# A change to a kernel

A Trainium2 kernel in raw Bass. Each change is traced through the code before it is run; then its result is given, and at the end why.

## The inputs

From the reference program:

~~~python
kernel_name = 'mk_prb_d2_jaxref_r8_a8e5d1'
~~~

The reference program's inputs, by name, type and shape:

~~~text
L0_attn_x: float32 [4, 256, 256]
L0_attn_w_qkv: float32 [256, 6144]
L0_attn_w_gates: float32 [256, 16]
L0_attn_w_out: float32 [2048, 256]
L0_ffn_router_weight: float32 [16, 256]
L0_ffn_e_bias: float32 [16]
L0_ffn_w_up: float32 [16, 256, 128]
L0_ffn_w_down: float32 [16, 128, 256]
L0_ffn_shared_up: float32 [256, 512]
L0_ffn_shared_down: float32 [512, 256]
L1_attn_Wq: float32 [2048, 256]
L1_attn_Wk: float32 [2048, 256]
L1_attn_Wv: float32 [2048, 256]
L1_attn_Wo: float32 [256, 2048]
L1_ffn_router_w: float32 [8, 256]
L1_ffn_gate_w: float32 [8, 704, 256]
L1_ffn_up_w: float32 [8, 704, 256]
L1_ffn_down_w: float32 [8, 256, 704]
~~~

## The kernel

This version passes the check below. Parts that the changes do not touch are left out, as marked.

~~~python
from contextlib import ExitStack
import concourse.bass as bass
from concourse import mybir
F32 = mybir.dt.float32
F32R = mybir.dt.float32r
U32 = mybir.dt.uint32
ALU = mybir.AluOpType
ACT = mybir.ActivationFunctionType
X_AXIS = mybir.AxisListType.X
P = 128
D = 256
KC = D // P
SEQS = 4
TILES = 8
TOK = TILES * P
HALF = TOK // 2
HEADS = 16
PAIRS = HEADS // 2
E0, SHARED, E1 = 16, 4, 8
UNITS = E0 + SHARED
FULL, TAIL = 5, 64
CH = FULL + 1
ROWS = 2 * P
SLOTS = 2 * TOK // ROWS + E1 - 1
JOBS = CH // 2
JOB_COLS = [2 * KC * 2 * P] * (JOBS - 1) + [KC * 2 * P + KC * P]
JOB_AT = [sum(JOB_COLS[:k]) for k in range(JOBS)]
GU = FULL * KC * 2 * P + KC * P
CAP = 50.0
SCALE = float(P) ** -0.5
CLIP = 1024.0
NEG = -1e30
EPS = 1e-5
def bass_two_layers(nc, x_d, const_d, alibi_d, qk_d, v_d, o_d, router_d, up_d, down_d, gu_d, down1_d,
                    route_d, sorted_d, outputs_d, out_d):
    with ExitStack() as ctx:
        def sb(name, shape, dt=F32):
            return ctx.enter_context(nc.sbuf_tensor(name, shape, dt))
        def sem(name):
            return ctx.enter_context(nc.semaphore(name))
        H1 = 2 * 2 * CH * HALF
        parts = sb("parts", [P, H1 + 2 * GU + 2 * CH * D], F32R)
        def region(at, *dims):
            n = 1
            for d in dims:
                n *= d
            names = " ".join(f"a{i}" for i in range(len(dims)))
            sizes = {f"a{i}": d for i, d in enumerate(dims)}
            return parts[:, at:at + n].rearrange(f"p ({names}) -> p {names}", **sizes)
        qk_w = region(0, 2, 2, KC, 2 * P)
        v_w = region(2048, 2, KC, 2 * P)
        h0_p = region(3072, 2, 2, TOK)
        z_p = region(7168, 2, 2, TOK)
        o_w = region(11264, 2, 2, D)
        h1_p = region(0, 2, 2, CH, ROWS)
        gu_w = region(H1, 2, GU)
        down1_w = region(H1 + 2 * GU, 2, CH, D)
        up_w = region(H1, 2, 2, KC, P)
        down_w = region(H1 + 1024, 2, 2, D)
        xn_t = sb("xn_t", [P, 2, KC, TOK], F32R)
        xs_t = xn_t[:, :, :, :].rearrange("p a b c -> p (a b c)")[:, 0:4 * KC * ROWS].rearrange(
            "p (a b c d) -> p a b c d", a=2, b=2, c=KC)
        router_w = sb("router_w", [P, 2, KC, 32], F32R)
        x_sb = sb("x_sb", [P, TILES, D])
# ... lines 65 to 67 left out
        y_back = qk[:, :, :, :].rearrange("p a b t -> p (a b t)").rearrange(
            "p (t c d) -> p t c d", t=TILES, c=2)
# ... lines 70 to 81 left out
        down1_raw = sb("down1_raw", [P, CH * D])
# ... lines 83 to 100 left out
        zeros = gu_raw[:, GU - D:GU]
# ... lines 102 to 126 left out
        weight = small[:, 2, 0:2 * TILES].rearrange("p (c t) -> p c t", c=2)
        groups = sb("groups", [P, TILES, 4])
        choice = sb("choice", [P, TILES, 16])
# ... lines 130 to 135 left out
        psum = ctx.enter_context(nc.psum_tensor("psum", [P, 8, 512], F32))
# ... lines 137 to 146 left out
        route_loaded, zeros_set, zeros_stored = sem("route_loaded"), sem("zeros_set"), sem("zeros_stored")
        selection_ready, placed, placed_read = sem("selection_ready"), sem("placed"), sem("placed_read")
        rows_ready, sorted_rows = sem("rows_ready"), sem("sorted_rows")
        xs_loaded = [sem(f"xs_loaded{s}") for s in range(2)]
        xs_turned, xs_hi, xs_split = sem("xs_turned"), sem("xs_hi"), sem("xs_split")
        y_copied, y_stored = sem("y_copied"), [sem(f"y_stored{s}") for s in range(2)]
        y_loaded = [sem(f"y_loaded{t}") for t in range(TILES)]
        qk_w_hi, qk_w_split = sem("qk_w_hi"), sem("qk_w_split")
        v_w_hi, v_w_split = sem("v_w_hi"), sem("v_w_split")
        o_w_hi, o_w_split = sem("o_w_hi"), sem("o_w_split")
        up_w_hi, up_w_split = sem("up_w_hi"), sem("up_w_split")
        down_w_hi, down_w_split = sem("down_w_hi"), sem("down_w_split")
        gu_w_hi, gu_w_split = sem("gu_w_hi"), sem("gu_w_split")
        down1_w_hi, down1_w_split = sem("down1_w_hi"), sem("down1_w_split")
# ... lines 161 to 177 left out
        gu_done, silu_done, mul_done, hid1_hi, hid1_split = (sem("gu_done"), sem("silu_done"), sem("mul_done"),
                                                             sem("hid1_hi"), sem("hid1_split"))
        down1_done, final = sem("down1_done"), sem("final")
# ... lines 181 to 185 left out
        def _(sp):
# ... lines 187 to 190 left out
            for L in range(2):
                W = 32 if L == 0 else E1
                def load_qk(h, s):
                    sp.dma_start(qk_raw[:, s, :], qk_d[L][h]).then_inc(qk_loaded[s], 16)
                def load_v(p):
                    sp.dma_start(v_raw[:, :], v_d[L][p]).then_inc(v_loaded, 16)
                def load_o(p):
                    sp.dma_start(o_raw[:, :], o_d[L][p]).then_inc(o_loaded, 16)
                def load_alibi(h, s):
                    sp.dma_start(alibi[:, s, :], alibi_d[h]).then_inc(alibi_loaded[s], 16)
# ... lines 201 to 212 left out
                if L == 0:
                    for u in range(2):
                        sp.dma_start(up_raw[:, u, :], up_d[u]).then_inc(up_loaded[u], 16)
                        sp.dma_start(down_raw[:, u, :], down_d[u]).then_inc(down_loaded[u], 16)
                    sp.dma_start(gu_raw[:, TILES * D:TILES * D + 2 * P + 16], route_d).then_inc(route_loaded, 16)
                    sp.wait_ge(zeros_set, 1)
                    with sp.Fori(0, SLOTS * 2) as i:
                        sp.dma_start(sorted_d[bass.ds(i * P, P), :], zeros).then_inc(zeros_stored, 16)
                def next_pair(p, first=False):
                    sp.wait_ge(qk_w_split, 2 * p + (L * HEADS + 1))
                    load_qk(2 * p + 2, 0)
                    sp.wait_ge(v_w_split, p + (L * PAIRS + 1))
                    load_v(p + 1)
                    sp.wait_ge(qk_w_split, 2 * p + (L * HEADS + 2))
                    load_qk(2 * p + 3, 1)
                    if not first:
                        sp.wait_ge(o_w_split, p + L * PAIRS)
                        load_o(p)
                    if L == 1:
                        sp.wait_ge(max_ready, 16 * p + 8)
                        load_alibi(2 * p + 2, 0)
                        sp.wait_ge(max_ready, 16 * p + 16)
                        load_alibi(2 * p + 3, 1)
# ... lines 236 to 247 left out
                else:
                    def load_rows(s, parity):
                        for i in range(2):
                            sp.dma_start(xs[:, parity, i, :],
                                         sorted_d[bass.ds(s * ROWS + i * P, P), :]).then_inc(xs_loaded[parity], 16)
                    def store_outputs(s, parity):
                        sp.wait_ge(y_copied, s + 1)
                        for i in range(2):
                            sp.dma_start(outputs_d[bass.ds(s * ROWS + i * P, P), :],
                                         y_out[:, parity, i, :]).then_inc(y_stored[parity], 16)
                    sp.wait_ge(sorted_rows, 16 * 2 * TILES)
                    for s in range(2):
# ... lines 260 to 265 left out
                            sp.wait_ge(xs_turned, 2 * i + (r + 2))
                            load_rows(2 * i + (r + 3), 1 - r)
                            store_outputs(2 * i + r, r)
                    for s in range(SLOTS - 3, SLOTS):
                        store_outputs(s, s % 2)
            for j in range(4):
                sp.wait_ge(final, 2 * j + 2)
                sp.dma_start(out_d[:, 2 * j:2 * j + 2, :], x_sb[:, 2 * j:2 * j + 2, :]).then_inc(stored, 16)
            sp.wait_ge(stored, 64)
        @block.tensor
        def _(pe):
            def product(out, w, x, first, last):
                nc.tensor.matmul(out, w[1], x[0], start=first, stop=False)
                nc.tensor.matmul(out, w[0], x[1], start=False, stop=False)
                return nc.tensor.matmul(out, w[0], x[0], start=False, stop=last)
            def xn_half(kc, half):
                return tuple(xn_t[:, i, kc, half * HALF:(half + 1) * HALF] for i in range(2))
            def xn_tile(kc, t):
                return tuple(xn_t[:, i, kc, t * P:(t + 1) * P] for i in range(2))
            def turn_xn(L, half):
                if L == 0 and half == 0:
                    pe.wait_ge(const_loaded, 16)
                pe.wait_ge(xn_ready, TILES * L + 4 * half + 4)
                for kc in range(KC):
                    for t in range(4):
                        last = nc.tensor.transpose(psum[:, 2 + 2 * half + kc, t * P:(t + 1) * P],
                                                   xn[L][:, 4 * half + t, kc * P:(kc + 1) * P], ident)
                    last.then_inc(xn_turned, 1)
            def router(L, half):
                W = 32 if L == 0 else E1
                if half == 0:
                    pe.wait_ge(router_split, L + 1)
                for t in range(4 * half, 4 * half + 4):
                    for kc in range(KC):
                        last = product(psum[:, 6, t * W:(t + 1) * W], xn_tile(kc, t),
                                       (router_w[:, 0, kc, 0:W], router_w[:, 1, kc, 0:W]), kc == 0, kc == KC - 1)
                if half == 1:
                    last.then_inc(logits_done, 1)
# ... lines 304 to 361 left out
            def turn_probs(head, first, b):
                pe.wait_ge(probs_ready, 4 * head + (b + 1))
                if not (first and b < 2):
                    pe.wait_ge(turned_copied, 4 * head + (b - 1))
                for c in range(3):
                    last = nc.tensor.transpose(psum[:, prt_bank[b % 2], c * P:(c + 1) * P],
                                               pr[:, b, c * P:(c + 1) * P], ident)
                last.then_inc(turned, 1)
# ... lines 370 to 434 left out
            def attend_last(L):
                for b in range(SEQS):
                    attend(L * HEADS + HEADS - 1, L * PAIRS + PAIRS - 1, 1, b, False)
            def up(u, s, first):
                pe.wait_ge(up_w_split, u + 1)
                for half in range(2):
                    if not first:
                        pe.wait_ge(relu_done, 2 * u + (half - 3))
                    for kc in range(KC):
                        w = tuple(up_w[:, s, i, kc, :] for i in range(2))
                        last = product(psum[:, up_bank[2 * s + half], :], w, xn_half(kc, half), kc == 0, kc == KC - 1)
                    last.then_inc(up_done, 1)
# ... lines 447 to 456 left out
            def down(u, s, first):
                pe.wait_ge(down_w_split, u + 1)
                for j in range(4):
                    down_two(u, s, j, 4 * u + j, first)
            def turn_rows(s, parity, bank):
                pe.wait_ge(xs_loaded[parity], 16 * s + (32 - 16 * parity))
                if isinstance(s, int) and s == 0:
                    pe.wait_ge(scores_read, 8 * HEADS)
                if not (isinstance(s, int) and s < 3):
                    pe.wait_ge(xs_split, s - 1)
                for kc in range(KC):
                    for i in range(2):
                        last = nc.tensor.transpose(psum[:, bank, kc * ROWS + i * P:kc * ROWS + (i + 1) * P],
                                                   xs[:, parity, i, kc * P:(kc + 1) * P], ident)
                last.then_inc(xs_turned, 1)
            def gate_up(s, parity, k):
                n = JOBS * s + k
                bank = 2 * ((JOBS * parity + k) % 2)
                if k == 0:
                    pe.wait_ge(xs_split, s + 1)
                pe.wait_ge(gu_w_split, n + 1)
                if not (isinstance(s, int) and JOBS * s + k < 2):
                    pe.wait_ge(mul_done, n - 1)
                for c in (2 * k, 2 * k + 1):
                    parts_of = 2 if c < FULL else 1
                    for g in range(parts_of):
                        for kc in range(KC):
                            col = c * KC * 2 * P + kc * parts_of * P + g * P
                            last = product(psum[:, up_bank[bank + c % 2], g * ROWS:(g + 1) * ROWS],
                                           (gu_w[:, 0, col:col + P], gu_w[:, 1, col:col + P]),
                                           (xs_t[:, parity, 0, kc, :], xs_t[:, parity, 1, kc, :]),
                                           kc == 0, kc == KC - 1)
                last.then_inc(gu_done, 1)
            def down1(s, parity):
                pe.wait_ge(down1_w_split, s + 1)
                pe.wait_ge(hid1_split, JOBS * s + JOBS)
                if not (isinstance(s, int) and s < 2):
                    pe.wait_ge(y_copied, s - 1)
                for i in range(2):
                    for c in range(CH):
                        h = tuple(h1_p[:, parity, part, c, i * P:(i + 1) * P] for part in range(2))
                        w = tuple(down1_w[:, part, c, :] for part in range(2))
                        last = product(psum[:, down_bank[parity], i * D:(i + 1) * D], h, w, c == 0, c == CH - 1)
                last.then_inc(down1_done, 1)
            def slot(s, parity, more=True):
                gate_up(s, parity, 0)
                if more:
                    turn_rows(s + 1, 1 - parity, 7 - parity)
                gate_up(s, parity, 1)
                down1(s - 1, 1 - parity)
                gate_up(s, parity, 2)
            for L in range(2):
                before = None if L == 0 else (o_added, 4 * PAIRS - 1)
                for half in range(2):
# ... lines 511 to 540 left out
                else:
# ... lines 542 to 547 left out
                    gate_up(0, 0, 2)
                    pe.wait_ge(pad_zero, 2)
                    slot(1, 1)
                    with pe.Fori(1, (SLOTS - 1) // 2) as i:
                        slot(2 * i, 0)
                        slot(2 * i + 1, 1)
                    slot(SLOTS - 1, 0, more=False)
                    down1(SLOTS - 1, 0)
        @block.scalar
        def _(act):
            def hi_part(dst, src):
                return nc.scalar.activation(dst, src, ACT.Copy)
            def split_router(L):
                W = 32 if L == 0 else E1
                act.wait_ge(router_loaded, 16 * (L + 1))
                if L == 1:
                    act.wait_ge(logits_done, 1)
                hi_part(router_w[:, 0, :, 0:W], router_raw[:, :, 0:W]).then_inc(router_hi, 1)
            def split_qk(L, p, s, old):
                head = 2 * p + (L * HEADS + s)
                act.wait_ge(qk_loaded[s], 16 * p + 16 * (L * PAIRS + 1))
                if old:
                    act.wait_ge(qk_done, 4 * head - 4)
                hi_part(qk_w[:, s, 0, :, :].rearrange("p a b -> p (a b)"), qk_raw[:, s, :]).then_inc(qk_w_hi, 1)
            def split_v(L, p, old):
                pair = p + L * PAIRS
                act.wait_ge(v_loaded, 16 * pair + 16)
                if old:
                    act.wait_ge(v_done, 4 * pair)
                hi_part(v_w[:, 0, :, :].rearrange("p a b -> p (a b)"), v_raw[:, :]).then_inc(v_w_hi, 1)
            def split_o(L, p, old):
                pair = p + L * PAIRS
                act.wait_ge(o_loaded, 16 * pair + 16)
                if old:
                    act.wait_ge(o_done, 4 * pair)
                hi_part(o_w[:, 0, :, :].rearrange("p a b -> p (a b)"), o_raw[:, :]).then_inc(o_w_hi, 1)
            def split_up(u, s, old):
                act.wait_ge(up_loaded[s], 8 * u + (16 - 8 * s))
                if old:
                    act.wait_ge(up_done, 2 * u - 2)
                hi_part(up_w[:, s, 0, :, :].rearrange("p a b -> p (a b)"), up_raw[:, s, :]).then_inc(up_w_hi, 1)
            def split_down(u, s, old):
                act.wait_ge(down_loaded[s], 8 * u + (16 - 8 * s))
                if old:
                    act.wait_ge(down_done, 4 * u - 4)
                hi_part(down_w[:, s, 0, :], down_raw[:, s, :]).then_inc(down_w_hi, 1)
            def split_gu(s, k):
                act.wait_ge(gu_loaded[k], 16 * s + 16)
                if not (isinstance(s, int) and s == 0):
                    act.wait_ge(gu_done, JOBS * s + (k - JOBS + 1))
                cols = slice(JOB_AT[k], JOB_AT[k] + JOB_COLS[k])
                hi_part(gu_w[:, 0, cols], gu_raw[:, cols]).then_inc(gu_w_hi, 1)
            def split_down1(s):
                act.wait_ge(down1_loaded, 16 * s + 16)
                if not (isinstance(s, int) and s == 0):
                    act.wait_ge(down1_done, s)
                hi_part(down1_w[:, 0, :, :].rearrange("p a b -> p (a b)"), down1_raw[:, :]).then_inc(down1_w_hi, 1)
            def take_rows(s, parity, bank):
                act.wait_ge(xs_turned, s + 1)
                hi_part(xs_t[:, parity, 0, :, :].rearrange("p c r -> p (c r)"), psum[:, bank, :]).then_inc(xs_hi, 1)
            def copy_turned(head, b):
                act.wait_ge(turned, 4 * head + (b + 1))
                nc.scalar.activation(pr_t[:, b, :], psum[:, prt_bank[b % 2], 0:3 * P],
                                     ACT.Copy).then_inc(turned_copied, 1)
            def softcap(head):
                for b in range(SEQS):
                    act.wait_ge(scores_done, 4 * head + (b + 1))
                    nc.scalar.activation(sc[:, b, :], psum[:, score_bank[b % 2], 0:3 * P], ACT.Tanh,
                                         scale=SCALE / CAP).then_inc(scores_read, 1)
# ... lines 617 to 629 left out
            def take_z(head, pair, s, old):
                for j in range(2):
                    act.wait_ge(z_done, 2 * head + (j + 1))
                    if old and s == 0 and j == 0:
                        act.wait_ge(o_done, 4 * pair)
                    hi_part(z_p[:, s, 0, j * HALF:(j + 1) * HALF], psum[:, z_bank[j], :]).then_inc(z_hi, 1)
            def copy_v(pair, j):
                act.wait_ge(v_done, 4 * pair + (j + 1))
                nc.scalar.activation(v_sb[:, 2 * j:2 * j + 2, :].rearrange("p a b -> p (a b)"),
                                     psum[:, proj_bank[j % 2], :], ACT.Copy).then_inc(v_copied, 1)
            def copy_qk(head, s, turning=None, jobs=range(4)):
                for j in jobs:
                    if turning is not None:
                        copy_turned(turning, j)
                    act.wait_ge(qk_done, 4 * head + (j + 1))
                    nc.scalar.activation(qk[:, s, j % 2, (j // 2) * HALF:(j // 2 + 1) * HALF],
                                         psum[:, proj_bank[j % 2], :], ACT.Copy).then_inc(qk_copied, 1)
            def pair_steps(L, p, first=False, last=False):
                pair = p + L * PAIRS
                def weights0():
                    if not last:
                        split_qk(L, p + 1, 0, True)
                    if not first:
                        split_o(L, p - 1, not (isinstance(p, int) and p == 1))
                def weights1():
                    if not last:
                        split_qk(L, p + 1, 1, True)
                        split_v(L, p + 1, True)
# ... lines 658 to 711 left out
            def unit(u, s, up_old, down_old, more=True):
                if more:
                    split_up(u + 1, 1 - s, up_old)
                act.wait_ge(hid_split, 2 * u)
                hidden(u, s)
                split_down(u, s, down_old)
            def silu(s, parity, k):
                n, at = JOBS * s + k, (JOBS * parity + k) % 2
                act.wait_ge(gu_done, n + 1)
                if not (isinstance(s, int) and JOBS * s + k < 2):
                    act.wait_ge(mul_done, n - 1)
                nc.scalar.activation(gate1[:, at, :, :], psum[:, 2 * at:2 * at + 2, 0:ROWS],
                                     ACT.Silu).then_inc(silu_done, 1)
            def take_hidden(s, parity, k):
                act.wait_ge(mul_done, JOBS * s + (k + 1))
                at = (JOBS * parity + k) % 2
                if k < JOBS - 1:
                    last = hi_part(h1_p[:, parity, 0, 2 * k:2 * k + 2, :], hid1[:, at, :, :])
                else:
                    hi_part(h1_p[:, parity, 0, 2 * k, :], hid1[:, at, 0, :])
                    last = hi_part(h1_p[0:TAIL, parity, 0, FULL, :], hid1[0:TAIL, at, 1, :])
                last.then_inc(hid1_hi, 1)
            def copy_outputs(s, parity):
                act.wait_ge(down1_done, s + 1)
                if not (isinstance(s, int) and s < 2):
                    act.wait_ge(y_stored[parity], 16 * s - 16 * parity)
                nc.scalar.activation(y_out[:, parity, :, :].rearrange("p i d -> p (i d)"),
                                     psum[:, down_bank[parity], :], ACT.Copy).then_inc(y_copied, 1)
            def slot(s, parity, more=True):
                silu(s, parity, 0)
                take_hidden(s - 1, 1 - parity, 2)
                if more:
                    split_gu(s + 1, 0)
                    take_rows(s + 1, 1 - parity, 7 - parity)
                silu(s, parity, 1)
                take_hidden(s, parity, 0)
                if more:
                    split_gu(s + 1, 1)
                copy_outputs(s - 1, 1 - parity)
                silu(s, parity, 2)
                take_hidden(s, parity, 1)
                split_down1(s)
                if more:
                    split_gu(s + 1, 2)
            for L in range(2):
                end = L * HEADS + HEADS - 1
                for half in range(2):
                    act.wait_ge(var_ready, 2 * L + half + 1)
                    tiles = slice(4 * half, 4 * half + 4)
                    nc.scalar.activation(std[:, tiles], var_eps[:, tiles], ACT.Sqrt).then_inc(std_ready, 1)
# ... lines 762 to 792 left out
                else:
# ... lines 794 to 802 left out
                    split_down1(0)
                    split_gu(1, 2)
                    slot(1, 1)
                    with act.Fori(1, (SLOTS - 1) // 2) as i:
                        slot(2 * i, 0)
                        slot(2 * i + 1, 1)
                    slot(SLOTS - 1, 0, more=False)
                    take_hidden(SLOTS - 1, 0, 2)
                    copy_outputs(SLOTS - 1, 0)
        @block.gpsimd
        def _(pool):
            def mask(head, b):
                pool.wait_ge(scores_read, 4 * head + (b + 1))
                blocks = sc[:, b, :].rearrange("p (c k) -> p c k", c=3)[:, 0:3:2, :]
                nc.gpsimd.tensor_tensor(blocks, blocks, future.unsqueeze(1).to_broadcast([P, 2, P]),
                                        ALU.add).then_inc(masked, 1)
            nc.gpsimd.memset(zeros, 0.0).then_inc(zeros_set, 1)
            pool.wait_ge(const_loaded, 16)
            with pool.Fori(0, HEADS) as head:
                for b in range(SEQS):
                    mask(head, b)
            pool.wait_ge(rows_ready, 1)
            pool.wait_ge(zeros_stored, 16 * 2 * SLOTS)
            pool.wait_ge(xn_ready, 2 * TILES)
            for t in range(TILES):
                for choice_no in range(2):
                    nc.gpsimd.indirect_dma_start(sorted_d, bass.IndirectOffsetOnAxis(token_row[:, choice_no, t:t + 1], 0),
                                                 xn[1][:, t, :], None).then_inc(sorted_rows, 16)
                    pool.wait_ge(sorted_rows, 32 * t + (16 * choice_no + 16))
            def gather_gu(s):
                for k in range(JOBS):
                    if s > 0:
                        pool.wait_ge(gu_w_split, JOBS * (s - 1) + k + 1)
                    nc.gpsimd.indirect_dma_start(gu_raw[:, JOB_AT[k]:JOB_AT[k] + JOB_COLS[k]], None, gu_d[k],
                                                 bass.IndirectOffsetOnAxis(weight_row[:, s:s + 1], 0)
                                                 ).then_inc(gu_loaded[k], 16)
            def gather_down(s):
                if s > 0:
                    pool.wait_ge(down1_w_split, s)
                nc.gpsimd.indirect_dma_start(down1_raw[:, :], None, down1_d,
                                             bass.IndirectOffsetOnAxis(weight_row[:, s:s + 1], 0)
                                             ).then_inc(down1_loaded, 16)
            gather_gu(0)
            gather_down(0)
            pool.wait_ge(qk_done, 8 * HEADS)
            for parity in range(2):
                nc.gpsimd.memset(h1_p[TAIL:P, parity, :, FULL, :].bitcast(F32), 0.0).then_inc(pad_zero, 1)
            gather_gu(1)
            for s in range(2, SLOTS):
                gather_gu(s)
                gather_down(s - 1)
            gather_down(SLOTS - 1)
            for parity in range(2):
                pool.wait_ge(y_stored[parity], 32 * ((SLOTS + 1 - parity) // 2))
            for t in range(TILES):
                for choice_no in range(2):
                    nc.gpsimd.indirect_dma_start(y_back[:, t, choice_no, :], None, outputs_d,
                                                 bass.IndirectOffsetOnAxis(token_row[:, choice_no, t:t + 1], 0)
                                                 ).then_inc(y_loaded[t], 16)
        @block.vector
        def _(dve):
            links = [0]
            def link(ins):
                links[0] += 1
                ins.then_inc(dve_chain, 1)
                dve.wait_ge(dve_chain, links[0])
            def lo_part(dst, src, hi):
                return nc.vector.tensor_tensor(dst, src, hi.bitcast(F32), ALU.subtract)
            def split_router(L):
                W = 32 if L == 0 else E1
                dve.wait_ge(router_hi, L + 1)
                lo_part(router_w[:, 1, :, 0:W], router_raw[:, :, 0:W], router_w[:, 0, :, 0:W]).then_inc(router_split, 1)
            def split_qk(L, p, s):
                head = 2 * p + (L * HEADS + s)
                dve.wait_ge(qk_w_hi, head + 1)
                lo_part(qk_w[:, s, 1, :, :].rearrange("p a b -> p (a b)"), qk_raw[:, s, :],
                        qk_w[:, s, 0, :, :].rearrange("p a b -> p (a b)")).then_inc(qk_w_split, 1)
            def split_v(L, p):
                dve.wait_ge(v_w_hi, p + (L * PAIRS + 1))
                lo_part(v_w[:, 1, :, :].rearrange("p a b -> p (a b)"), v_raw[:, :],
                        v_w[:, 0, :, :].rearrange("p a b -> p (a b)")).then_inc(v_w_split, 1)
            def split_o(L, p):
                dve.wait_ge(o_w_hi, p + (L * PAIRS + 1))
                lo_part(o_w[:, 1, :, :].rearrange("p a b -> p (a b)"), o_raw[:, :],
                        o_w[:, 0, :, :].rearrange("p a b -> p (a b)")).then_inc(o_w_split, 1)
            def split_up(u, s):
                dve.wait_ge(up_w_hi, u + 1)
                lo_part(up_w[:, s, 1, :, :].rearrange("p a b -> p (a b)"), up_raw[:, s, :],
                        up_w[:, s, 0, :, :].rearrange("p a b -> p (a b)")).then_inc(up_w_split, 1)
            def split_down(u, s):
                dve.wait_ge(down_w_hi, u + 1)
                lo_part(down_w[:, s, 1, :], down_raw[:, s, :], down_w[:, s, 0, :]).then_inc(down_w_split, 1)
            def split_gu(s, k):
                dve.wait_ge(gu_w_hi, JOBS * s + (k + 1))
                cols = slice(JOB_AT[k], JOB_AT[k] + JOB_COLS[k])
                lo_part(gu_w[:, 1, cols], gu_raw[:, cols], gu_w[:, 0, cols]).then_inc(gu_w_split, 1)
            def split_down1(s):
                dve.wait_ge(down1_w_hi, s + 1)
                lo_part(down1_w[:, 1, :, :].rearrange("p a b -> p (a b)"), down1_raw[:, :],
                        down1_w[:, 0, :, :].rearrange("p a b -> p (a b)")).then_inc(down1_w_split, 1)
            def take_rows(s, parity, bank):
                dve.wait_ge(xs_hi, s + 1)
                lo_part(xs_t[:, parity, 1, :, :].rearrange("p c r -> p (c r)"), psum[:, bank, :],
                        xs_t[:, parity, 0, :, :].rearrange("p c r -> p (c r)")).then_inc(xs_split, 1)
            def variances(L, half):
                tiles = range(4 * half, 4 * half + 4)
                if L == 0:
                    dve.wait_ge(x_loaded[half], 16)
                for t in tiles:
                    if L == 1 and t % 2 == 0:
                        dve.wait_ge(y_added, 4 * (UNITS - 2) + last_jobs.index((UNITS - 1, t // 2)) + 1)
                    last = nc.vector.bn_stats(stats[:, t, :], x_sb[:, t, :])
                link(last)
                for t in tiles:
                    last = nc.vector.bn_aggr(mean_var[:, t, :], stats[:, t, :])
                link(last)
                four = slice(4 * half, 4 * half + 4)
                nc.vector.tensor_scalar(var_eps[:, four], mean_var[:, four, 1], EPS, None,
                                        ALU.add).then_inc(var_ready, 1)
# ... lines 922 to 933 left out
            def split_xn(L, half):
                for kc in range(KC):
                    dve.wait_ge(xn_hi, 4 * L + 2 * half + kc + 1)
                    cols = slice(half * HALF, (half + 1) * HALF)
                    lo_part(xn_t[:, 1, kc, cols], psum[:, 2 + 2 * half + kc, :],
                            xn_t[:, 0, kc, cols]).then_inc(xn_split, 1)
# ... lines 940 to 950 left out
            def router_scores(L):
                W = 32 if L == 0 else E1
# ... lines 953 to 992 left out
            def choose0_rank(t):
                rank_of(choice[:, t:t + 4, :], E0, 4, beats, ties, tri16, rank[:, t:t + 4, :])
            def choose0_weights():
                prob = sig[:, :, 0:E0]
                link(nc.vector.tensor_scalar(rank[:, :, :], rank[:, :, :], 2.0, None, ALU.is_lt))
                link(nc.vector.tensor_tensor(rank[:, :, :], rank[:, :, :], prob, ALU.mult))
                link(nc.vector.tensor_reduce(per_tile[:, 0, :], rank[:, :, :], X_AXIS, ALU.add))
                link(nc.vector.tensor_scalar(per_tile[:, 0, :], per_tile[:, 0, :], 1e-20, None, ALU.add))
                link(nc.vector.reciprocal(per_tile[:, 1, :], per_tile[:, 0, :]))
                link(nc.vector.tensor_tensor(coef[:, :, 0:E0], rank[:, :, :],
                                             per_tile[:, 1, :].unsqueeze(2).to_broadcast([P, TILES, E0]), ALU.mult))
            def choose1():
                rank_of(sig[:, :, 0:E1], E1, TILES, beats1, ties1, tri8, rank[:, :, 0:E1])
                chosen = selected.rearrange("p (t e) -> p t e", e=E1)
                nc.vector.tensor_scalar(chosen, rank[:, :, 0:E1], 2.0, None, ALU.is_lt).then_inc(selection_ready, 1)
                dve.wait_ge(selection_ready, 1)
                link(nc.vector.tensor_tensor(coef[:, :, 0:E1], chosen, sig[:, :, 0:E1], ALU.mult))
            def read_places():
                dve.wait_ge(placed, 1)
                n = TILES * E1
                dve.wait_ge(zeros_stored, 16 * 2 * SLOTS)
                nc.vector.tensor_copy(position, psum[:, score_bank[1], 0:n])
                nc.vector.tensor_copy(count, psum[:, score_bank[1], n:n + E1]).then_inc(placed_read, 1)
                dve.wait_ge(placed_read, 1)
            def choose_rows():
                link(nc.vector.tensor_scalar(used, count, 0.5, None, ALU.is_gt))
                for k in range(1, TOK // ROWS):
# ... lines 1020 to 1050 left out
            def clip_scores(head):
                for b in range(SEQS):
                    dve.wait_ge(scores_done, 4 * head + (b + 1))
                    nc.vector.tensor_scalar(sc[:, b, :], psum[:, score_bank[b % 2], 0:3 * P], -CLIP / SCALE,
                                            CLIP / SCALE, ALU.max, ALU.min).then_inc(scores_read, 1)
# ... lines 1056 to 1077 left out
                def gate_at(b):
                    return sig[:, 2 * b:2 * b + 2, bass.ds(2 * p + (E0 + s), 1)].rearrange("p a b -> p (a b)")
                def add(j):
                    if adding is not None:
                        add_out(adding, j)
# ... lines 1083 to 1097 left out
            def take_z(head, s):
                for j in range(2):
                    dve.wait_ge(z_hi, 2 * head + (j + 1))
                    cols = slice(j * HALF, (j + 1) * HALF)
                    lo_part(z_p[:, s, 1, cols], psum[:, z_bank[j], :], z_p[:, s, 0, cols]).then_inc(z_split, 1)
            def add_out(pair, j):
                dve.wait_ge(o_done, 4 * pair + (j + 1))
                x2 = x_sb[:, 2 * j:2 * j + 2, :].rearrange("p a b -> p (a b)")
                nc.vector.tensor_tensor(x2, psum[:, proj_bank[j % 2], :], x2, ALU.add).then_inc(o_added, 1)
# ... lines 1107 to 1159 left out
            def hidden_lo(u, s):
                for half in range(2):
                    dve.wait_ge(hid_hi, 2 * u + (half + 1))
                    cols = slice(half * HALF, (half + 1) * HALF)
                    lo_part(h0_p[:, s, 1, cols], hid[:, half, :], h0_p[:, s, 0, cols]).then_inc(hid_split, 1)
# ... lines 1165 to 1178 left out
            def add_unit(u):
                for j in range(4):
                    add_two(u, j, 4 * u + j)
            def unit(u, s, more=True):
                if more:
                    split_up(u + 1, 1 - s)
                hidden_lo(u, s)
                split_down(u, s)
                add_unit(u - 1)
            def multiply(s, parity, k):
                n, at = JOBS * s + k, (JOBS * parity + k) % 2
                dve.wait_ge(silu_done, n + 1)
                if not (isinstance(s, int) and JOBS * s + k < 2):
                    dve.wait_ge(hid1_split, n - 1)
                if k < JOBS - 1:
                    last = nc.vector.tensor_tensor(hid1[:, at, :, :], gate1[:, at, :, :],
                                                   psum[:, 2 * at:2 * at + 2, ROWS:2 * ROWS], ALU.mult)
                else:
                    nc.vector.tensor_tensor(hid1[:, at, 0, :], gate1[:, at, 0, :], psum[:, 2 * at, ROWS:2 * ROWS],
                                            ALU.mult)
                    last = nc.vector.tensor_tensor(hid1[0:TAIL, at, 1, :], gate1[0:TAIL, at, 1, :],
                                                   psum[TAIL:2 * TAIL, 2 * at + 1, 0:ROWS], ALU.mult)
                last.then_inc(mul_done, 1)
            def take_hidden(s, parity, k):
                dve.wait_ge(hid1_hi, JOBS * s + (k + 1))
                at = (JOBS * parity + k) % 2
                if k < JOBS - 1:
                    last = lo_part(h1_p[:, parity, 1, 2 * k:2 * k + 2, :], hid1[:, at, :, :],
                                   h1_p[:, parity, 0, 2 * k:2 * k + 2, :])
                else:
                    lo_part(h1_p[:, parity, 1, 2 * k, :], hid1[:, at, 0, :], h1_p[:, parity, 0, 2 * k, :])
                    last = lo_part(h1_p[0:TAIL, parity, 1, FULL, :], hid1[0:TAIL, at, 1, :],
                                   h1_p[0:TAIL, parity, 0, FULL, :])
                last.then_inc(hid1_split, 1)
            def slot(s, parity, more=True):
                multiply(s, parity, 0)
                take_hidden(s - 1, 1 - parity, 2)
                if more:
                    split_gu(s + 1, 0)
                    take_rows(s + 1, 1 - parity, 7 - parity)
                multiply(s, parity, 1)
                take_hidden(s, parity, 0)
                if more:
                    split_gu(s + 1, 1)
                multiply(s, parity, 2)
                take_hidden(s, parity, 1)
                split_down1(s)
                if more:
                    split_gu(s + 1, 2)
            def add_choices(t):
                dve.wait_ge(y_loaded[t], 32)
                link(nc.vector.scalar_tensor_tensor(out=x_sb[:, t, :], in0=y_back[:, t, 0, :],
                                                    scalar=weight[:, 0, t:t + 1], in1=x_sb[:, t, :],
                                                    op0=ALU.mult, op1=ALU.add))
                nc.vector.scalar_tensor_tensor(out=x_sb[:, t, :], in0=y_back[:, t, 1, :],
                                               scalar=weight[:, 1, t:t + 1], in1=x_sb[:, t, :],
                                               op0=ALU.mult, op1=ALU.add).then_inc(final, 1)
            for L in range(2):
                variances(L, 0)
                normalise_x(L, 0)
                if L == 1:
                    for n in range(4, 8):
# ... lines 1241 to 1257 left out
                def add_last_out():
                    for j in range(4):
                        add_out(L * PAIRS + PAIRS - 1, j)
# ... lines 1261 to 1274 left out
                else:
# ... lines 1276 to 1285 left out
                    split_down1(0)
                    split_gu(1, 2)
                    slot(1, 1)
                    with dve.Fori(1, (SLOTS - 1) // 2) as i:
                        slot(2 * i, 0)
                        slot(2 * i + 1, 1)
                    slot(SLOTS - 1, 0, more=False)
                    take_hidden(SLOTS - 1, 0, 2)
                    dve.wait_ge(o_added, 8 * PAIRS)
                    for t in range(TILES):
                        add_choices(t)
def kernel(L0_attn_x, L0_attn_w_qkv, L0_attn_w_gates, L0_attn_w_out, L0_ffn_router_weight, L0_ffn_e_bias,
           L0_ffn_w_up, L0_ffn_w_down, L0_ffn_shared_up, L0_ffn_shared_down, L1_attn_Wq, L1_attn_Wk, L1_attn_Wv,
           L1_attn_Wo, L1_ffn_router_w, L1_ffn_gate_w, L1_ffn_up_w, L1_ffn_down_w):
    import numpy as np
    import concourse.bacc as bacc
    from concourse.bass_utils import run_bass_kernel_spmd
    def a(v):
        return np.asarray(v)
    def chunks(w):
        return w.reshape(KC, P, -1).transpose(1, 0, 2)
    def attention_weights(wq, wk, wv, wo):
        q, k = (chunks(w).reshape(P, KC, HEADS, P).transpose(2, 0, 1, 3) for w in (wq, wk))
        qk = np.concatenate([q, k], axis=3).reshape(HEADS, P, KC * 2 * P)
        v = chunks(wv).reshape(P, KC, PAIRS, 2 * P).transpose(2, 0, 1, 3).reshape(PAIRS, P, KC * 2 * P)
        o = wo.reshape(PAIRS, 2, P, D).transpose(0, 2, 1, 3).reshape(PAIRS, P, 2 * D)
        return qk, v, o
    HD = HEADS * P
# ... lines 1314 to 1322 left out
    def inner(w):
        w = w.transpose(0, 2, 1).reshape(E1, KC, P, -1).transpose(0, 2, 1, 3)
        return w[..., 0:wide].reshape(E1, P, KC, FULL, P).transpose(0, 1, 3, 2, 4), w[..., wide:]
# ... lines 1326 to 1332 left out
    def before(n):
        return np.broadcast_to(np.tril(np.ones((n, n), np.float32), -1).reshape(1, n * n), (P, n * n))
# ... lines 1335 to 1349 left out
    def give(name, array):
        arrays[name] = np.ascontiguousarray(array)
        return nc.dram_tensor(name, arrays[name].shape, F32, kind="ExternalInput").ap()
# ... lines 1353 to 1361 left out
    sorted_d = nc.dram_tensor("sorted_rows", (SLOTS * ROWS, D), F32, kind="Internal").ap()
    outputs_d = nc.dram_tensor("expert_outputs", (SLOTS * ROWS, D), F32, kind="Internal").ap()
    out_d = nc.dram_tensor("out", (P, TILES, D), F32, kind="ExternalOutput").ap()
# ... lines 1365 to 1369 left out
~~~

## The check

Each version is built for the chip and then run in the instruction-level simulator with its race detector on. The run must end, and the outputs must be finite and agree with the reference within bounds. A version can fail by a data race, a semaphore race, a deadlock, NaN or inf, wrong values, a read of memory that it has not written, or a refusal by the build. The simulator fills memory that was never written with NaN and refuses most reads of bytes that still belong to an earlier tile. The race detector takes semaphore waits and drains, with what follows from them, as order. Queue order serves between TensorE's matmuls and transposes, except in the row-tile case below; on another engine it does not order a compute instruction's write after an earlier compute instruction's read, whatever the distance. It also counts as data races, when nothing orders them, two engines on one PSUM bank and 32-partition quadrant, reads included; two matmuls from different row tiles of one tiling mode into one bank and quadrant; and two Pool instructions in which different Q7 cores both read or both write the same 16 partitions, the cores being counted from each operand's start partition. A wait on an engine's compute instruction covers its earlier compute instructions. Most reads of SBUF or PSUM bytes last written under another tensor's name are refused, padding included.

## Change 1, to the kernel above

~~~diff
--- before.py
+++ after.py
@@ -55,6 +55,7 @@
         h1_p = region(0, 2, 2, CH, ROWS)
         gu_w = region(H1, 2, GU)
         down1_w = region(H1 + 2 * GU, 2, CH, D)
+        last_down_w = gu_w[:, :, 0:CH * D].rearrange("p a (c d) -> p a c d", c=CH)
         up_w = region(H1, 2, 2, KC, P)
         down_w = region(H1 + 1024, 2, 2, D)
         xn_t = sb("xn_t", [P, 2, KC, TOK], F32R)
@@ -218,6 +219,9 @@
                     sp.wait_ge(zeros_set, 1)
                     with sp.Fori(0, SLOTS * 2) as i:
                         sp.dma_start(sorted_d[bass.ds(i * P, P), :], zeros).then_inc(zeros_stored, 16)
+                    for i in range(2):
+                        at_row = (SLOTS - 1) * ROWS + i * P
+                        sp.dma_start(outputs_d[at_row:at_row + P, :], zeros).then_inc(zeros_stored, 16)
                 def next_pair(p, first=False):
                     sp.wait_ge(qk_w_split, 2 * p + (L * HEADS + 1))
                     load_qk(2 * p + 2, 0)
@@ -269,7 +273,7 @@
                     for s in range(SLOTS - 3, SLOTS):
                         store_outputs(s, s % 2)
             for j in range(4):
-                sp.wait_ge(final, 2 * j + 2)
+                sp.wait_ge(final, TILES + 2 * j + 2)
                 sp.dma_start(out_d[:, 2 * j:2 * j + 2, :], x_sb[:, 2 * j:2 * j + 2, :]).then_inc(stored, 16)
             sp.wait_ge(stored, 64)
         @block.tensor
@@ -487,7 +491,7 @@
                                            (xs_t[:, parity, 0, kc, :], xs_t[:, parity, 1, kc, :]),
                                            kc == 0, kc == KC - 1)
                 last.then_inc(gu_done, 1)
-            def down1(s, parity):
+            def down1(s, parity, weights=down1_w):
                 pe.wait_ge(down1_w_split, s + 1)
                 pe.wait_ge(hid1_split, JOBS * s + JOBS)
                 if not (isinstance(s, int) and s < 2):
@@ -495,13 +499,12 @@
                 for i in range(2):
                     for c in range(CH):
                         h = tuple(h1_p[:, parity, part, c, i * P:(i + 1) * P] for part in range(2))
-                        w = tuple(down1_w[:, part, c, :] for part in range(2))
+                        w = tuple(weights[:, part, c, :] for part in range(2))
                         last = product(psum[:, down_bank[parity], i * D:(i + 1) * D], h, w, c == 0, c == CH - 1)
                 last.then_inc(down1_done, 1)
-            def slot(s, parity, more=True):
+            def slot(s, parity):
                 gate_up(s, parity, 0)
-                if more:
-                    turn_rows(s + 1, 1 - parity, 7 - parity)
+                turn_rows(s + 1, 1 - parity, 7 - parity)
                 gate_up(s, parity, 1)
                 down1(s - 1, 1 - parity)
                 gate_up(s, parity, 2)
@@ -551,8 +554,10 @@
                     with pe.Fori(1, (SLOTS - 1) // 2) as i:
                         slot(2 * i, 0)
                         slot(2 * i + 1, 1)
-                    slot(SLOTS - 1, 0, more=False)
-                    down1(SLOTS - 1, 0)
+                    for k in range(JOBS):
+                        gate_up(SLOTS - 1, 0, k)
+                    down1(SLOTS - 2, 1)
+                    down1(SLOTS - 1, 0, last_down_w)
         @block.scalar
         def _(act):
             def hi_part(dst, src):
@@ -597,11 +602,13 @@
                     act.wait_ge(gu_done, JOBS * s + (k - JOBS + 1))
                 cols = slice(JOB_AT[k], JOB_AT[k] + JOB_COLS[k])
                 hi_part(gu_w[:, 0, cols], gu_raw[:, cols]).then_inc(gu_w_hi, 1)
-            def split_down1(s):
+            def split_down1(s, weights=down1_w):
                 act.wait_ge(down1_loaded, 16 * s + 16)
-                if not (isinstance(s, int) and s == 0):
+                if isinstance(s, int) and s == SLOTS - 1:
+                    act.wait_ge(gu_done, JOBS * s + 2)
+                elif not (isinstance(s, int) and s == 0):
                     act.wait_ge(down1_done, s)
-                hi_part(down1_w[:, 0, :, :].rearrange("p a b -> p (a b)"), down1_raw[:, :]).then_inc(down1_w_hi, 1)
+                hi_part(weights[:, 0, :, :].rearrange("p a b -> p (a b)"), down1_raw[:, :]).then_inc(down1_w_hi, 1)
             def take_rows(s, parity, bank):
                 act.wait_ge(xs_turned, s + 1)
                 hi_part(xs_t[:, parity, 0, :, :].rearrange("p c r -> p (c r)"), psum[:, bank, :]).then_inc(xs_hi, 1)
@@ -737,22 +744,30 @@
                     act.wait_ge(y_stored[parity], 16 * s - 16 * parity)
                 nc.scalar.activation(y_out[:, parity, :, :].rearrange("p i d -> p (i d)"),
                                      psum[:, down_bank[parity], :], ACT.Copy).then_inc(y_copied, 1)
-            def slot(s, parity, more=True):
+            def slot(s, parity):
                 silu(s, parity, 0)
                 take_hidden(s - 1, 1 - parity, 2)
-                if more:
-                    split_gu(s + 1, 0)
-                    take_rows(s + 1, 1 - parity, 7 - parity)
+                split_gu(s + 1, 0)
+                take_rows(s + 1, 1 - parity, 7 - parity)
                 silu(s, parity, 1)
                 take_hidden(s, parity, 0)
-                if more:
-                    split_gu(s + 1, 1)
+                split_gu(s + 1, 1)
+                take_hidden(s, parity, 1)
                 copy_outputs(s - 1, 1 - parity)
+                split_down1(s)
                 silu(s, parity, 2)
-                take_hidden(s, parity, 1)
-                split_down1(s)
-                if more:
-                    split_gu(s + 1, 2)
+                split_gu(s + 1, 2)
+            def last_slot(s):
+                silu(s, 0, 0)
+                take_hidden(s - 1, 1, 2)
+                silu(s, 0, 1)
+                take_hidden(s, 0, 0)
+                split_down1(s, last_down_w)
+                silu(s, 0, 2)
+                take_hidden(s, 0, 1)
+                take_hidden(s, 0, 2)
+                copy_outputs(s - 1, 1)
+                copy_outputs(s, 0)
             for L in range(2):
                 end = L * HEADS + HEADS - 1
                 for half in range(2):
@@ -806,9 +821,7 @@
                     with act.Fori(1, (SLOTS - 1) // 2) as i:
                         slot(2 * i, 0)
                         slot(2 * i + 1, 1)
-                    slot(SLOTS - 1, 0, more=False)
-                    take_hidden(SLOTS - 1, 0, 2)
-                    copy_outputs(SLOTS - 1, 0)
+                    last_slot(SLOTS - 1)
         @block.gpsimd
         def _(pool):
             def mask(head, b):
@@ -822,7 +835,7 @@
                 for b in range(SEQS):
                     mask(head, b)
             pool.wait_ge(rows_ready, 1)
-            pool.wait_ge(zeros_stored, 16 * 2 * SLOTS)
+            pool.wait_ge(zeros_stored, 16 * 2 * (SLOTS + 1))
             pool.wait_ge(xn_ready, 2 * TILES)
             for t in range(TILES):
                 for choice_no in range(2):
@@ -852,10 +865,11 @@
                 gather_gu(s)
                 gather_down(s - 1)
             gather_down(SLOTS - 1)
-            for parity in range(2):
-                pool.wait_ge(y_stored[parity], 32 * ((SLOTS + 1 - parity) // 2))
-            for t in range(TILES):
-                for choice_no in range(2):
+            for choice_no in (1, 0):
+                for parity in range(2):
+                    before = SLOTS - choice_no
+                    pool.wait_ge(y_stored[parity], 32 * ((before + 1 - parity) // 2))
+                for t in range(TILES):
                     nc.gpsimd.indirect_dma_start(y_back[:, t, choice_no, :], None, outputs_d,
                                                  bass.IndirectOffsetOnAxis(token_row[:, choice_no, t:t + 1], 0)
                                                  ).then_inc(y_loaded[t], 16)
@@ -896,10 +910,10 @@
                 dve.wait_ge(gu_w_hi, JOBS * s + (k + 1))
                 cols = slice(JOB_AT[k], JOB_AT[k] + JOB_COLS[k])
                 lo_part(gu_w[:, 1, cols], gu_raw[:, cols], gu_w[:, 0, cols]).then_inc(gu_w_split, 1)
-            def split_down1(s):
+            def split_down1(s, weights=down1_w):
                 dve.wait_ge(down1_w_hi, s + 1)
-                lo_part(down1_w[:, 1, :, :].rearrange("p a b -> p (a b)"), down1_raw[:, :],
-                        down1_w[:, 0, :, :].rearrange("p a b -> p (a b)")).then_inc(down1_w_split, 1)
+                lo_part(weights[:, 1, :, :].rearrange("p a b -> p (a b)"), down1_raw[:, :],
+                        weights[:, 0, :, :].rearrange("p a b -> p (a b)")).then_inc(down1_w_split, 1)
             def take_rows(s, parity, bank):
                 dve.wait_ge(xs_hi, s + 1)
                 lo_part(xs_t[:, parity, 1, :, :].rearrange("p c r -> p (c r)"), psum[:, bank, :],
@@ -1010,7 +1024,7 @@
             def read_places():
                 dve.wait_ge(placed, 1)
                 n = TILES * E1
-                dve.wait_ge(zeros_stored, 16 * 2 * SLOTS)
+                dve.wait_ge(zeros_stored, 16 * 2 * (SLOTS + 1))
                 nc.vector.tensor_copy(position, psum[:, score_bank[1], 0:n])
                 nc.vector.tensor_copy(count, psum[:, score_bank[1], n:n + E1]).then_inc(placed_read, 1)
                 dve.wait_ge(placed_read, 1)
@@ -1210,28 +1224,33 @@
                     last = lo_part(h1_p[0:TAIL, parity, 1, FULL, :], hid1[0:TAIL, at, 1, :],
                                    h1_p[0:TAIL, parity, 0, FULL, :])
                 last.then_inc(hid1_split, 1)
-            def slot(s, parity, more=True):
+            def slot(s, parity):
                 multiply(s, parity, 0)
                 take_hidden(s - 1, 1 - parity, 2)
-                if more:
-                    split_gu(s + 1, 0)
-                    take_rows(s + 1, 1 - parity, 7 - parity)
+                split_gu(s + 1, 0)
+                take_rows(s + 1, 1 - parity, 7 - parity)
                 multiply(s, parity, 1)
                 take_hidden(s, parity, 0)
-                if more:
-                    split_gu(s + 1, 1)
-                multiply(s, parity, 2)
+                split_gu(s + 1, 1)
                 take_hidden(s, parity, 1)
                 split_down1(s)
-                if more:
-                    split_gu(s + 1, 2)
-            def add_choices(t):
-                dve.wait_ge(y_loaded[t], 32)
-                link(nc.vector.scalar_tensor_tensor(out=x_sb[:, t, :], in0=y_back[:, t, 0, :],
-                                                    scalar=weight[:, 0, t:t + 1], in1=x_sb[:, t, :],
-                                                    op0=ALU.mult, op1=ALU.add))
-                nc.vector.scalar_tensor_tensor(out=x_sb[:, t, :], in0=y_back[:, t, 1, :],
-                                               scalar=weight[:, 1, t:t + 1], in1=x_sb[:, t, :],
+                multiply(s, parity, 2)
+                split_gu(s + 1, 2)
+            def last_slot(s):
+                multiply(s, 0, 0)
+                take_hidden(s - 1, 1, 2)
+                multiply(s, 0, 1)
+                take_hidden(s, 0, 0)
+                split_down1(s, last_down_w)
+                take_hidden(s, 0, 1)
+                multiply(s, 0, 2)
+                take_hidden(s, 0, 2)
+            def add_choice(choice_no, t):
+                dve.wait_ge(y_loaded[t], 32 - 16 * choice_no)
+                if choice_no == 0:
+                    dve.wait_ge(final, t + 1)
+                nc.vector.scalar_tensor_tensor(out=x_sb[:, t, :], in0=y_back[:, t, choice_no, :],
+                                               scalar=weight[:, choice_no, t:t + 1], in1=x_sb[:, t, :],
                                                op0=ALU.mult, op1=ALU.add).then_inc(final, 1)
             for L in range(2):
                 variances(L, 0)
@@ -1289,11 +1308,11 @@
                     with dve.Fori(1, (SLOTS - 1) // 2) as i:
                         slot(2 * i, 0)
                         slot(2 * i + 1, 1)
-                    slot(SLOTS - 1, 0, more=False)
-                    take_hidden(SLOTS - 1, 0, 2)
+                    last_slot(SLOTS - 1)
                     dve.wait_ge(o_added, 8 * PAIRS)
-                    for t in range(TILES):
-                        add_choices(t)
+                    for choice_no in (1, 0):
+                        for t in range(TILES):
+                            add_choice(choice_no, t)
 def kernel(L0_attn_x, L0_attn_w_qkv, L0_attn_w_gates, L0_attn_w_out, L0_ffn_router_weight, L0_ffn_e_bias,
            L0_ffn_w_up, L0_ffn_w_down, L0_ffn_shared_up, L0_ffn_shared_down, L1_attn_Wq, L1_attn_Wk, L1_attn_Wv,
            L1_attn_Wo, L1_ffn_router_w, L1_ffn_gate_w, L1_ffn_up_w, L1_ffn_down_w):
~~~

### Trace

1. The diff, hunk by hunk.
- `last_down_w`: a view of `gu_w` columns 0:1536 (CH*D = 6*256), both parts.
- SP: two more `zeros` stores, into `outputs_d` rows 3584 to 3839 (SLOTS = 15, ROWS = 256), on `zeros_stored`.
- SP: `final` waits become 8+2j+2.
- PE: `down1` takes `weights`; `slot` loses `more`; the tail is gate_up(14, 0..2), down1(13), down1(14).
- ACT: `split_down1` takes `weights` and, at s = 14, waits on `gu_done`; `slot` is reordered; `last_slot` is new.
- Pool: `zeros_stored` wait becomes 512; the final gathers run choice 1 first, after 14 slots are stored, then choice 0.
- DVE: `split_down1`, the `zeros_stored` wait, `slot`, `last_slot`, and `add_choice` with `y_loaded[t]` waits of 16 and 32.

2. Does `last_down_w` overwrite weights still in use? JOB_AT = 0, 1024, 2048, so columns 0:1536 belong to jobs 0 and 1. ACT waits `gu_done` >= 3*14+2 = 44, which counts gate_up(14,0) and gate_up(14,1). Job 2 reads from column 2048. gate_up(14,1) itself waited for `gu_w_split` 44, so the DVE's earlier reads and writes there are over. The DVE's low part follows `down1_w_hi` 15. PE reads it after `down1_w_split` 15. The tensor is still `parts`, dtype F32R, and the shape [128, 256] per chunk is unchanged. This closes.

3. `down1_raw` for slot 14: gather_down(14) waits `down1_w_split` 14, so split_down1(13) has read it. The gather reaches 16*15 = 240 on `down1_loaded`, the value ACT waits for. `down1_w` keeps slot 13's weights until the late down1(13), since slot 14 uses the other area.

4. Reordered `slot`, middle trip s = 6. ACT take_hidden(6,1) waits `mul_done` 20, from multiply(6,1), which precedes it on DVE. copy_outputs(5) waits `down1_done` 6; down1(5) needs `hid1_split` 18, given by take_hidden(5,2) earlier in the slot. split_down1(6) needs gather_down(6): Pool reaches it after gather_gu(7), which needs `gu_w_split` 21, set in slot 5, and `down1_w_split` 6, also set in slot 5. DVE multiply(6,2) then waits `silu_done` 21, and gate_up(6,2) needs `gu_w_split` 21 and `mul_done` 19. There is no cycle.

5. Buffers in that order: silu(6,2) rewrites the `gate1` half of job 0 after `mul_done` 19. multiply(6,2) rewrites the `hid1` half of job 0 after `hid1_split` 19, which follows ACT's `hid1_hi` 19. `h1_p` of parity 0 was read by down1(4), and ACT had waited `down1_done` 5 in slot 5. All are ordered.

6. The last slot. DVE: multiply(14,0) needs `silu_done` 43; take_hidden(13,2) needs `hid1_hi` 42; multiply(14,1) needs `hid1_split` 42; split_down1(14) needs `down1_w_hi` 15; take_hidden(14,1) needs `hid1_hi` 44. ACT gives these in the same sequence, except `hid1_split` 42, which DVE's own take_hidden(13,2) gives, with silu(14,2) waiting `gu_done` 45 and `mul_done` 43. gate_up(14,2) needs `gu_w_split` 45 and `mul_done` 43. down1(13) needs `y_copied` 12 and down1(14) needs 13, both set by slot 13. copy_outputs(13) needs `y_stored[1]` 192 and copy_outputs(14) needs `y_stored[0]` 224, from slots 0 to 12. No deadlock appears.

7. `zeros_stored`: 30 + 2 stores of 16 give 512 = 16*2*16, matching both printed waits. Waits in left-out lines are unknown. `zeros` is written before `zeros_set`, and gather_gu follows the 512 wait, so it cannot overwrite the source. The later store_outputs(14) to the same rows follows the weight gathers, which follow that wait.

8. Pool's early waits: for choice 1, before = 14 gives `y_stored[0]` 32*7 = 224 and `y_stored[1]` 32*7 = 224. Slot 14's stores add to `y_stored[0]` only after ACT itself saw 224, so the wait at 224 is clean. For choice 0 they are 256 and 224.

9. Does the choice 1 gather conflict with store_outputs(14)? The gather is given all of `outputs_d`, and nothing orders it against the stores to rows 3584 to 3839. Whether choice 1 rows can lie there depends on `token_row`, made in left-out lines (choose_rows, place_tokens). The added zeros suggest those rows count as read, but the printed lines do not settle it. It remains a possible data race.

10. `y_loaded[t]`: can the wait at 16 be met by other increments? Each `y_loaded[t]` gets 16 from the choice 1 gather and 16 from the choice 0 gather. DVE waits `y_loaded[t], 32 - 16 * choice_no`, so 16 for choice 1. Between the gathers Pool waits only on `y_stored`: 256 says slot 14's rows are stored, nothing about the choice 1 gathers. There is no wait on `y_loaded` on Pool, nor on `final`.

11. So for t = 7 the choice 1 gather may be in flight when the choice 0 gather for t = 7 is issued. The Trainium skill's DMA page says that a DMA's 16 counts come from engines that finish independently, and that two DMAs sharing a semaphore in flight let an intermediate wait pass before the first has landed. It also says that one queue does not order completion. The value 16 can thus be a mix, and the DVE would read `y_back[:, t, 1, :]` early. Before the change the only wait was 32, the whole sum, so this hazard is new.

12. Remaining places: `final` goes 1 to 16; DVE's own waits t+1 order the second add after the first on each tile, and SP's 10, 12, 14, 16 match the second round. `o_added` is still awaited before the adds.

13. Weighed: the weight reuse, slot order and counts hold. The `y_loaded` wait at 16 is unsafe on the printed lines for every schedule, since no order exists between the two increments. The overlap on `outputs_d` is a second, less settled candidate that might be reported as a data race first. The forecast is a semaphore race on `y_loaded`.

Verdict before the run: it fails with a semaphore race (chance of passing: 20 in 100).

### Result

The version failed with a semaphore race.

~~~text
SemaphoreRace: Pool (I-5090) increments semaphore 134:y_loaded0 from 16 to 32 and is not ordered after DVE (I-6846)'s wait for it >= 16, which can be met by Pool (I-5064) (incremented it to 16) and also by this update: on hardware the wait may pass after either.
~~~

## Trying a fix

Steps 10 and 11 found this: I-5064 and I-5090 are tile 0's choice 1 and choice 0 gathers, and I-6846 is `add_choice(1, 0)`'s wait for 16. The repair must order each second gather after its tile's first 16 counts; a Pool wait does so without new semaphores.

~~~diff
--- before.py
+++ after.py
@@ -871,4 +871,6 @@
                     pool.wait_ge(y_stored[parity], 32 * ((before + 1 - parity) // 2))
                 for t in range(TILES):
+                    if choice_no == 0:
+                        pool.wait_ge(y_loaded[t], 16)
                     nc.gpsimd.indirect_dma_start(y_back[:, t, choice_no, :], None, outputs_d,
                                                  bass.IndirectOffsetOnAxis(token_row[:, choice_no, t:t + 1], 0)
~~~

Pool now issues each choice 0 gather only after the choice 1 gather gave its 16 counts, so the increment to 32 follows the counted one on all eight semaphores. The new wait needs only a gather already issued, so it adds no cycle. The remaining risk is step 9's: the choice 1 gathers name all of `outputs_d` while slot 14's stores may be in flight. Chance of passing: 70 in 100.

The patched version passed the check.

The run confirms that the wait on `y_loaded[t]` removes the race on these semaphores and that no other check fails; the patched version was not run on a chip. The patch cures the fault. It gives up the overlap of a tile's choice 1 gather with its choice 0 gather. "The repair must order each second gather" is too strong: a semaphore for each choice and tile would also serve.

## Why change 1 failed

For a wait for at least a count, an increment that it did not count is safe when ordered after the wait, or after the increments that the wait counted. The `y_stored` waits on Pool gave neither. Before the change the one wait was for 32, the sum of both gathers, so no intermediate value mattered.

The rule comes from the message and the checker's settled behaviour. The Trainium skill's DMA page gives the hardware reason: a DMA's counts come from engines that finish independently. By that page a chip could read stale bytes of `y_back[:, t, 1, :]`; not run.

The trace in hindsight. The forecast was right. Steps 10 and 11 decided it, and they hold. The counts also hold on recount: 512 for `zeros_stored`, 44 for `gu_done`, 224 and 256 for `y_stored`.

Step 9 rested on left-out lines: whether choice 1 rows can lie in the last slot depends on `token_row`. The patched version keeps the order of choice 1 before choice 0 and the same stores to `outputs_d`, with no new wait between the choice 1 gathers and slot 14's stores, and it passed. So the checker reports no race there; that settles nothing about the chip. The pass also bears out the slot order of steps 4 to 6 and the weight reuse of step 2 under the simulator.

To carry over. When a wait for the sum of two DMAs on one semaphore is split into a wait for each, check that the second DMA's increment is ordered after the first wait or after the first DMA's full count; otherwise add that order, as the patch does, or give each its own semaphore.
